# Routing one-hot construction: batched builds on the vector and pool engines with two-slot buffers, scalar engine dropped, placement matmuls unrolled

A Trainium2 kernel in raw Bass, reviewed for correctness before it was run.

## The reference

~~~python
import numpy as np
import jax
import jax.numpy as jnp
def _softmax(x, axis=-1):
    return jax.nn.softmax(x, axis=axis)
def _gelu(x):
    return jax.nn.gelu(x, approximate=True)
def _silu(x):
    return jax.nn.silu(x)
def _sigmoid(x):
    return jax.nn.sigmoid(x)
def _layernorm(x, axis=-1, eps=1e-05):
    m = jnp.mean(x, axis=axis, keepdims=True)
    v = jnp.var(x, axis=axis, keepdims=True)
    return (x - m) / jnp.sqrt(v + eps)
def _scatter_add(tgt, idx, src, axis=0):
    return tgt.at[idx].add(src)
def _segment_sum(src, seg, n):
    return jax.ops.segment_sum(src, seg, n)
kernel_name = 'mk_xattn_ffn_d1_seqx_r4_84614f'
def setup_inputs(seed: int=0):
    np.random.seed(seed)
    _w = jnp.asarray
    def _rec_inputs():
        import jax
        import jax.numpy as jnp
        _rk = jax.random.key(seed)
        x = 7.22e-05 + 1 * jax.random.normal(jax.random.fold_in(_rk, 1), (8, 512, 512), jnp.float32)
        _lenS = 512 - jax.random.randint(jax.random.fold_in(_rk, 7), (8,), 0, max(1, 512 // 4) + 1, jnp.int32)
        _lenS2 = 64 - jax.random.randint(jax.random.fold_in(_rk, 8), (8,), 0, max(1, 64 // 4) + 1, jnp.int32)
        _ctx_512P = jax.random.normal(jax.random.fold_in(_rk, 11), (8, 16, 128), jnp.float32)
        _ctx_512c = jax.random.dirichlet(jax.random.fold_in(_rk, 511), 0.3 * jnp.ones((16,), jnp.float32), (8, 64))
        _ctx_512t = jnp.einsum('bsk,bkd->bsd', _ctx_512c, _ctx_512P)
        _ctx_512t = _ctx_512t * jax.lax.rsqrt(jnp.mean(jnp.square(_ctx_512t)) + 1e-12) * 0.953939
        ctx_512 = -0.000514642 + 1.00011 * (_ctx_512t + 0.3 * jax.random.normal(jax.random.fold_in(_rk, 611), (8, 64, 128), jnp.float32))
        return (x, ctx_512)
    x, ctx_512 = _rec_inputs()
    def _L0_xattn_setup():
        import jax, jax.numpy as jnp
        import numpy as np
        B, S, H, NH, L = (2, 512, 512, 16, 128)
        HD = H // NH
        key = jax.random.key(seed)
        k1, k2, k3, k4, k5 = jax.random.split(key, 5)
        scale = 0.02
        return {'q': jax.random.normal(k1, (B, S, H), dtype=jnp.float32), 'latent_kv': jax.random.normal(k2, (B, S, L), dtype=jnp.float32), 'Wq': jax.random.normal(k3, (H, H), dtype=jnp.float32) * scale, 'Wkv_expand': jax.random.normal(k4, (2 * H, L), dtype=jnp.float32) * scale, 'Wout': jax.random.normal(k5, (H, H), dtype=jnp.float32) * scale}
    _L0_xattn_all = _L0_xattn_setup()
    _L0_xattn_in = {k: v for k, v in _L0_xattn_all.items() if k in ('Wq', 'Wkv_expand', 'Wout')}
    del _L0_xattn_all
    def _L0_ffn_setup():
        import jax, jax.numpy as jnp
        import numpy as np
        H = 512
        E = 8
        K = 2
        I = 256
        NS = 1
        B, S = (2, 512)
        key = jax.random.key(seed)
        ks = jax.random.split(key, 12)
        std = 0.02
        return {'hidden_states': jax.random.normal(ks[0], (B, S, H), dtype=jnp.float32), 'router_w': jax.random.normal(ks[1], (E, H), dtype=jnp.float32) * std, 'wg': jax.random.normal(ks[2], (E, H, I), dtype=jnp.float32) * std, 'wu': jax.random.normal(ks[3], (E, H, I), dtype=jnp.float32) * std, 'wd': jax.random.normal(ks[4], (E, I, H), dtype=jnp.float32) * std, 'sg_w': jax.random.normal(ks[5], (H, I * NS), dtype=jnp.float32) * std, 'sg_b': jnp.zeros((I * NS,), dtype=jnp.float32), 'su_w': jax.random.normal(ks[6], (H, I * NS), dtype=jnp.float32) * std, 'su_b': jnp.zeros((I * NS,), dtype=jnp.float32), 'sd_w': jax.random.normal(ks[7], (I * NS, H), dtype=jnp.float32) * std, 'sd_b': jnp.zeros((H,), dtype=jnp.float32)}
    _L0_ffn_all = _L0_ffn_setup()
    _L0_ffn_in = {k: v for k, v in _L0_ffn_all.items() if k in ('router_w', 'wg', 'wu', 'wd', 'sg_w', 'sg_b', 'su_w', 'su_b', 'sd_w', 'sd_b')}
    del _L0_ffn_all
    return {'x': x, 'ctx_512': ctx_512, 'L0_xattn_Wq': _L0_xattn_in['Wq'], 'L0_xattn_Wkv_expand': _L0_xattn_in['Wkv_expand'], 'L0_xattn_Wout': _L0_xattn_in['Wout'], 'L0_ffn_router_w': _L0_ffn_in['router_w'], 'L0_ffn_wg': _L0_ffn_in['wg'], 'L0_ffn_wu': _L0_ffn_in['wu'], 'L0_ffn_wd': _L0_ffn_in['wd'], 'L0_ffn_sg_w': _L0_ffn_in['sg_w'], 'L0_ffn_sg_b': _L0_ffn_in['sg_b'], 'L0_ffn_su_w': _L0_ffn_in['su_w'], 'L0_ffn_su_b': _L0_ffn_in['su_b'], 'L0_ffn_sd_w': _L0_ffn_in['sd_w'], 'L0_ffn_sd_b': _L0_ffn_in['sd_b']}
def reference(x, ctx_512, L0_xattn_Wq, L0_xattn_Wkv_expand, L0_xattn_Wout, L0_ffn_router_w, L0_ffn_wg, L0_ffn_wu, L0_ffn_wd, L0_ffn_sg_w, L0_ffn_sg_b, L0_ffn_su_w, L0_ffn_su_b, L0_ffn_sd_w, L0_ffn_sd_b):
    import jax
    import jax.numpy as jnp
    def _L0_xattn_ref(q, latent_kv, Wq, Wkv_expand, Wout):
        import jax, jax.numpy as jnp
        import numpy as np
        B, S, H, NH, L = (2, 512, 512, 16, 128)
        HD = H // NH
        b, sq, _ = q.shape
        sk = latent_kv.shape[1]
        qp = q @ Wq.T
        kv = latent_kv @ Wkv_expand.T
        k, v = jnp.split(kv, 2, axis=-1)
        qh = qp.reshape(b, sq, NH, HD).transpose(0, 2, 1, 3)
        kh = k.reshape(b, sk, NH, HD).transpose(0, 2, 1, 3)
        vh = v.reshape(b, sk, NH, HD).transpose(0, 2, 1, 3)
        inv_sqrt_d = 1.0 / jnp.sqrt(jnp.float32(HD))
        scores = jnp.einsum('bhqd,bhkd->bhqk', qh, kh) * inv_sqrt_d
        causal = jnp.tril(jnp.ones((sq, sk), dtype=bool))
        scores = jnp.where(causal, scores, jnp.finfo(scores.dtype).min)
        attn = jax.nn.softmax(scores, axis=-1)
        out = jnp.einsum('bhqk,bhkd->bhqd', attn, vh)
        out = out.transpose(0, 2, 1, 3).reshape(b, sq, H)
        return out @ Wout.T
    def _L0_ffn_ref(hidden_states, router_w, wg, wu, wd, sg_w, sg_b, su_w, su_b, sd_w, sd_b):
        import jax, jax.numpy as jnp
        import numpy as np
        H = 512
        E = 8
        K = 2
        I = 256
        NS = 1
        B, S = (2, 512)
        x = hidden_states.reshape(-1, H)
        T = x.shape[0]
        logits = x @ router_w.T
        scores, top_idx = jax.lax.top_k(logits, K)
        comb = jnp.zeros((T, E), dtype=x.dtype).at[jnp.arange(T)[:, None], top_idx].set(scores)
        g = jnp.einsum('td,edi->eti', x, wg)
        u = jnp.einsum('td,edi->eti', x, wu)
        h = jax.nn.silu(g) * u
        y = jnp.einsum('eti,eid->etd', h, wd)
        moe_out = jnp.einsum('etd,te->td', y, comb)
        se = jax.nn.silu(x @ sg_w + sg_b) * (x @ su_w + su_b) @ sd_w + sd_b
        out = (moe_out + se).reshape(hidden_states.shape)
        return out
    x = x + _L0_xattn_ref(_layernorm(x, axis=-1), ctx_512, L0_xattn_Wq, L0_xattn_Wkv_expand, L0_xattn_Wout)
    x = x + _L0_ffn_ref(_layernorm(x, axis=-1), L0_ffn_router_w, L0_ffn_wg, L0_ffn_wu, L0_ffn_wd, L0_ffn_sg_w, L0_ffn_sg_b, L0_ffn_su_w, L0_ffn_su_b, L0_ffn_sd_w, L0_ffn_sd_b)
    return x
_drawn_inputs = setup_inputs
def setup_inputs(seed=0):
    import zlib
    import numpy as np
    out = dict(_drawn_inputs(seed))
    spreads = {'L0_ffn_sg_b': (0.0, 0.8), 'L0_ffn_su_b': (0.0, 0.8), 'L0_ffn_sd_b': (0.0, 0.1)}
    factors = {'L0_xattn_Wq': 23.894}
    for name, (base, spread) in spreads.items():
        noise = np.random.default_rng([zlib.crc32(name.encode()), seed]).standard_normal(out[name].shape)
        drawn = base * np.exp(spread * noise) if base else spread * noise
        out[name] = jnp.asarray(drawn.astype(out[name].dtype))
    for name, factor in factors.items():
        out[name] = (out[name] * factor).astype(out[name].dtype)
    return out
~~~

## The kernel before

This version passed the check below.

Parts that the change does not touch are left out, as marked.

~~~python
import concourse.bass as bass
from concourse import mybir
from contextlib import ExitStack
F32 = mybir.dt.float32
F16 = mybir.dt.float16
I32 = mybir.dt.int32
U32 = mybir.dt.uint32
ALU = mybir.AluOpType
ACT = mybir.ActivationFunctionType
AX = mybir.AxisListType
P = 128
B, S, H = 8, 512, 512
NH, HD = 16, 32
SK, L = 64, 128
E, I = 8, 256
C = H // P
CI = I // P
PAIRS = NH // 2
HPC = P // HD
TPB = S // P
T = B * S // P
TOKENS = T * P
SLOTS = 2 * T + E - 1
VW = HD + 1
ROW = H + E
EPS = 1e-5
BIG = 3.4e38
FAR = 8192.0
TINY = 2.0 ** -50
SCALE = float(HD) ** -0.5
GU = C * 2 * I
WE = GU + CI * H
PIECE = 512
PIECES = WE // PIECE
W_UP = 2.0 ** 14
X_UP = 2.0 ** 11
P_UP = 2.0 ** 14
KV_UP = 2.0 ** 6
Q_DOWN = 2.0 ** -20
XW = 1.0 / (X_UP * W_UP)
M_CTX, M_WK, M_WV, M_WQ, M_WO, M_GU, M_DOWN, M_BIAS, M_R = range(9)
N_MAG = 9
MAGS = N_MAG - M_WO
(S_K, S_V, S_EXP, S_X1, S_GU, S_HID, S_BASE, S_R, S_TMP, S_TMP2) = range(10)
N_SC = 10
def xattn_moe(nc, x, ctxT, wqT, wkT, wvT, woT, routerT, experts, shared, sh_b, sd_b, out):
    xn_dram = nc.dram_tensor("normed_tokens", [TOKENS, ROW], F32, kind="Internal").ap()
    mag_dram = nc.dram_tensor("magnitudes", [E * P * 3], F32, kind="Internal").ap()
    stack = ExitStack()
    with stack:
        def sb(name, shape, dt=F32):
            return stack.enter_context(nc.sbuf_tensor(name, shape, dt))
        def sem(name):
            return stack.enter_context(nc.semaphore(name))
# ... lines 55 to 119 left out
        TE = T * E
        def scratch(n):
            return kv_store[:, n * TE:(n + 1) * TE]
        (eq, oneh1, oneh2, second, both, totals, ones_te, cum, before, rank_all, selected,
         steps128, rev) = [scratch(n) for n in range(13)]
        te = dict(t=T, e=E)
        xn2_flat = xn2[:, :, :].rearrange("p a h -> p (a h)")
        x_flat = x_in[:, :, :].rearrange("p a h -> p (a h)")
        small = x_flat[:, 0:8 * T]
        picked = x_flat[:, 256:256 + 12 * T].rearrange("p (n k t) -> p n k t", n=6, k=2)
        picked_i = x_flat[:, 640:640 + 4 * T].bitcast(I32).rearrange("p (n k t) -> p n k t", n=2, k=2)
        SE = SLOTS * E
        se_tab = x_flat[:, 768:768 + SE].rearrange("p (s e) -> p s e", e=E)
        iota_e = x_flat[:, 1360:1360 + E]
        e_scales = x_flat[:, 1368:1368 + 3 * E].rearrange("p (n e) -> p n e", n=3)
        tri = xn1[:, 0:P]
        ones_pp = xn1[:, P:2 * P]
        iota_p = xn1[:, 2 * P:3 * P]
        distance = shared_y[:, :].rearrange("p (i q) -> p i q", i=4)
        iota_s = xn1[:, 3 * P:3 * P + SLOTS]
        token_no = small[:, 0:T]
        probs_flat = probs[:, :, :].rearrange("p h k -> p (h k)")
        hot_lo = probs_flat[:, 0:4 * P].bitcast(F16).rearrange("p (n q) -> p n q", n=8)
        hot_hi = probsT[:, :, :, :].rearrange("p v r q -> p (v r q)")[:, 0:8 * SLOTS].rearrange("p (n s) -> p n s", n=8)
        y_scale_at = xn2_flat[:, 0:SE].rearrange("p (s e) -> p s e", e=E)
        at_tabs = [gate_up[:, n * SLOTS:(n + 1) * SLOTS] for n in range(4)]
        gate_scale_at, up_scale_at = at_tabs[0:2]
        gather_at, add_at = [a.bitcast(U32) for a in at_tabs[2:4]]
        expert_of = sb("expert_of", [1, SLOTS], I32)
        gather_now = sb("gather_now", [P, 4], U32)
        add_now = sb("add_now", [P, 2], U32)
        xgT = [xn2T, attnT]
        XG_BANK, GU_BANK, HT_BANK, DOWN_BANK = (0, 4), 1, 2, 3
        y = xy
        attn_flat = attn[:, :, :].rearrange("p h d -> p (h d)")
        silu_g = attn_flat[:, 0:I]
        y_w = sb("y_w", [P, 2, 1])
        y_w_terms = sb("y_w_terms", [P, E])
        psum = stack.enter_context(nc.psum_tensor("psum", [P, 8, 512], F32))
        def bank(n, k=1):
            return psum[:, n:n + k, :].rearrange("p n w -> p (n w)")
        def flat(t4):
            return t4.rearrange("p c q -> p (c q)")
        waits_met = sem("waits_met")
        ctx_in, wq_in, wo_in, wsh_in, bias_in = [sem(n) for n in ("ctx_in", "wq_in", "wo_in", "wsh_in", "bias_in")]
        const_made, const_ready, kv_zeroed = sem("const_made"), sem("const_ready"), sem("kv_zeroed")
# ... lines 166 to 177 left out
        ln_eps = [sem("ln1_eps"), sem("ln2_eps")]
        ln_pow = [sem("ln1_pow"), sem("ln2_pow")]
        ln_rstd = [sem("ln1_rstd"), sem("ln2_rstd")]
        xn1_ready, xn1T_mm, xn1T_hi, xn1T_ready, q_mm, qT_hi, qT_ready = [sem(n) for n in (
            "xn1_ready", "xn1T_mm", "xn1T_hi", "xn1T_ready", "q_mm", "qT_hi", "qT_ready")]
        scores_mm, masked, max_ready, shifted, probs_ready = [sem(n) for n in (
            "scores_mm", "masked", "max_ready", "shifted", "probs_ready")]
        probsT_mm, probsT_hi, probsT_ready, av_mm, recip_ready, attn_ready = [sem(n) for n in (
            "probsT_mm", "probsT_hi", "probsT_ready", "av_mm", "recip_ready", "attn_ready")]
        attnT_mm, attnT_hi, attnT_ready, proj_mm, x1_ready, x1b_ready = [sem(n) for n in (
            "attnT_mm", "attnT_hi", "attnT_ready", "proj_mm", "x1_ready", "x1b_ready")]
        xn2_ready, xn2T_mm, xn2T_hi, xn2T_ready, gu_mm, gu_ready, gu_prod, tanh_ready = [sem(n) for n in (
            "xn2_ready", "xn2T_mm", "xn2T_hi", "xn2T_ready", "gu_mm", "gu_ready", "gu_prod", "tanh_ready")]
        hid_ready, hidT_mm, hidT_hi, logits_ready, hidT_ready, down_mm, shared_ready, base_ready, base_stored = [
            sem(n) for n in ("hid_ready", "hidT_mm", "hidT_hi", "logits_ready", "hidT_ready", "down_mm",
                             "shared_ready", "base_ready", "base_stored")]
        xn2_stored = [sem(f"xn2_stored{i}") for i in range(2)]
        route_const, route_chain, both_ready, rank_mm = [sem(n) for n in (
            "route_const", "route_chain", "both_ready", "rank_mm")]
        places_ready, hot_hi_ready, hot_used, list_ready, distance_ready = [sem(n) for n in (
            "places_ready", "hot_hi_ready", "hot_used", "list_ready", "distance_ready")]
        hot_lo_ready = [sem(n) for n in ("hot_lo_by_vector", "hot_lo_by_pool", "hot_lo_by_scalar")]
        lo_set = sem("lo_set")
        gather_set, add_set = sem("gather_set"), sem("add_set")
        gathered = [sem(f"gathered{i}") for i in range(4)]
        xg_mm, xgT_hi, xgT_ready, egu_mm, silu_ready, ehid_ready, ehidT_mm, ehidT_hi, ehidT_ready = [sem(n) for n in (
            "xg_mm", "xgT_hi", "xgT_ready", "egu_mm", "silu_ready", "ehid_ready", "ehidT_mm", "ehidT_hi",
            "ehidT_ready")]
        edown_mm, y_w_made, y_w_ready, y_ready, y_added = [sem(n) for n in (
            "edown_mm", "y_w_made", "y_w_ready", "y_ready", "y_added")]
        def live(tile):
            return not isinstance(tile, int) or 0 <= tile < T
        def wait(eng, semaphore, value):
            if not isinstance(value, int) or value > 0:
                eng.wait_ge(semaphore, value)
        def plain(eng):
            eng.sem_inc(waits_met, 1)
        def over_tiles(eng, step, behind):
            for b in range(2):
                for j in range(TPB):
# ... lines 218 to 223 left out
        def elive(tile):
            return not isinstance(tile, int) or 0 <= tile < SLOTS
        def over_list(eng, step, behind):
            for q in range(2):
                for j in range(4):
# ... lines 229 to 250 left out
        def _(sp):
            def load_x(b, j):
                tile = TPB * b + j
                wait(sp, x1_ready, tile - 3)
                sp.dma_start(x_in[:, j, 0:H], x[bass.ds(tile * P, P), :]).then_inc(x_loaded[j], 16)
            def load_expert(e):
                sp.dma_start(exp_raw[:, bass.ds(e * WE, WE)],
                             experts[:, bass.ds(e, 1), :].rearrange("p o w -> p (o w)")).then_inc(expert_in, 16)
            def through_dram(e):
                here = mag_dram[bass.ds(e * P * 3, P * 3)]
# ... lines 261 to 263 left out
                sp.dma_start(mag_rows[:, :], here.partition_broadcast(P)).then_inc(e_mags_back, 16)
            def step(b, j):
                tile = TPB * b + j
                t4 = tile - 4
                if live(tile + 1) and not (isinstance(b, int) and (b, j) == (0, 0)):
                    load_x(*((b, j + 1) if j < 3 else (b + 1, 0)))
                if live(t4):
                    sp.wait_ge(logits_ready, 2 * (t4 + 1))
                    sp.dma_start(xn_dram[bass.ds(t4 * P, P), :], xn2[:, j % 2, :]).then_inc(xn2_stored[j % 2], 16)
                e = found(b + 1)
                if j == 0 and isinstance(b, int) and b == 2:
# ... lines 275 to 282 left out
                if live(t4):
                    sp.wait_ge(base_ready, t4 + 1)
                    sp.dma_start(out[bass.ds(t4 * P, P), :], base).then_inc(base_stored, 16)
                if j == 3 and found(b) is not None:
                    through_dram(b)
# ... lines 288 to 311 left out
        def _(pool):
# ... lines 313 to 338 left out
            def low_piece(e, k):
                pool.wait_ge(piece_hi, 2 * (e * PIECES + k + 1))
                plain(pool)
                pool.tensor_tensor(split_piece(e, 1, k), piece[:, :], split_piece(e, 0, k),
                                   ALU.subtract).then_inc(piece_split, 1)
            def step(b, j):
                tile = TPB * b + j
                t3, t4 = tile - 3, tile - 4
# ... lines 347 to 353 left out
                if live(t4):
                    pool.wait_ge(shared_ready, t4 + 1)
                    pool.tensor_tensor(base, base, shared_y[:, :], ALU.add).then_inc(base_ready, 1)
                if live(t3):
                    pool.wait_ge(gu_ready, t3 + 1)
# ... lines 359 to 369 left out
            pool.memset(tri, 1.0).then_inc(route_const, 1)
            pool.memset(ones_pp, 1.0).then_inc(route_const, 1)
            pool.wait_ge(route_const, 1)
            pool.affine_select(out=tri, in_=tri, compare_op=ALU.is_ge, fill=0.0, base=-1,
                               pattern=[[1, P]], channel_multiplier=-1).then_inc(route_const, 1)
            def iota(dst, pattern, base_value, per_partition):
                pool.iota(dst, pattern=pattern, base=base_value, channel_multiplier=per_partition,
                          allow_small_or_imprecise_dtypes=True).then_inc(route_const, 1)
            iota(rev.rearrange("p (t e) -> p t e", **te), [[0, T], [-1, E]], E, 0)
            iota(steps128.rearrange("p (e t) -> p e t", **te), [[0, E], [P, T]], 0, 0)
            iota(iota_p, [[1, P]], 0, 0)
            iota(iota_s, [[1, SLOTS]], 0, 0)
            iota(iota_e, [[1, E]], 0, 0)
            iota(token_no.rearrange("p (h t) -> p h t", h=2), [[0, 2], [P, T // 2]], 1, 1)
            lo_places = picked[:, 3, 0, :]
            lo_now = small[:, T:T + 4]
            def hot_lows(quad):
                if not isinstance(quad, int):
                    pool.wait_ge(hot_lo_ready[1], 3 * quad)
                    plain(pool)
                pool.tensor_copy(lo_now, lo_places[:, bass.ds(4 * quad, 4)]).then_inc(lo_set, 1)
                pool.wait_ge(lo_set, quad + 1)
                for i in range(1, 4):
                    if not isinstance(quad, int):
                        pool.wait_ge(hot_used, 8 * quad + (2 * i - 7))
                    plain(pool)
                    pool.tensor_scalar(hot_lo[:, 2 * i, :], iota_p, lo_now[:, i:i + 1], None, ALU.is_equal
                                       ).then_inc(hot_lo_ready[1], 1)
            pool.wait_ge(places_ready, 1)
            hot_lows(0)
            with pool.Fori(1, T // 4) as quad:
                hot_lows(quad)
            pool.wait_ge(list_ready, 1)
            for i in range(2):
                pool.wait_ge(xn2_stored[i], 16 * T // 2)
            pool.wait_ge(base_stored, 16 * T)
            def gather(tile, ring):
                wait(pool, y_w_ready, tile - 3)
                plain(pool)
                pool.tensor_copy(gather_now[:, ring:ring + 1], gather_at[:, bass.ds(tile, 1)]).then_inc(gather_set, 1)
                pool.wait_ge(gather_set, tile + 1)
                plain(pool)
                pool.indirect_dma_start(x_in[:, ring, :], None, xn_dram,
                                        bass.IndirectOffsetOnAxis(gather_now[:, ring:ring + 1], 0)
                                        ).then_inc(gathered[ring], 16)
            def add(tile, ring):
                plain(pool)
                pool.tensor_copy(add_now[:, ring:ring + 1], add_at[:, bass.ds(tile, 1)]).then_inc(add_set, 1)
                pool.wait_ge(add_set, tile + 1)
                pool.wait_ge(y_ready, tile + 1)
# ... lines 420 to 432 left out
            for t in range(SLOTS // 4 * 4, SLOTS + 6):
                if t < SLOTS:
                    gather(t, t % 4)
                add(t - 6, t % 2)
            pool.wait_ge(y_added, 16 * SLOTS)
        @block.scalar
        def _(act):
            def copy(dst, src, scale, done):
                act.activation(dst, src, ACT.Copy, scale=scale).then_inc(done, 1)
            def first_weights():
                act.wait_ge(scales_ready, 1)
# ... lines 444 to 463 left out
            def high_piece(e, k):
# ... lines 465 to 470 left out
                copy(piece[:, :], raw_piece(e, k), esc_now, piece_hi)
            def step(b, j):
                tile = TPB * b + j
                t1, t2, t3, t4 = [tile - n for n in range(1, 5)]
# ... lines 475 to 485 left out
                if live(t3):
                    act.wait_ge(ln_rstd[1], t3 + 1)
                    wait(act, xn2_stored[(j + 1) % 2], 16 * (TPB // 2 * b + (j - 3) // 2))
                    act.activation(xn2[:, (j + 1) % 2, 0:H], x1, ACT.Identity, bias=rstd[:, 1, 2:3],
                                   scale=rstd[:, 1, 1:2]).then_inc(xn2_ready, 1)
                if live(t1):
                    act.wait_ge(q_mm, t1 + 1)
# ... lines 493 to 513 left out
                if live(tile):
                    act.wait_ge(ln_rstd[0], tile + 1)
                    act.activation(xn1[:, :], x_in[:, j, 0:H], ACT.Identity, bias=rstd[:, 0, 2:3],
                                   scale=rstd[:, 0, 1:2]).then_inc(xn1_ready, 1)
                if live(t2):
                    act.wait_ge(attnT_mm, t2 + 1)
# ... lines 520 to 528 left out
                if live(t3):
                    act.wait_ge(gu_ready, t3 + 1)
                    act.activation(hid[:, :], gate_up[:, 0:I], ACT.Tanh, scale=0.5).then_inc(tanh_ready, 1)
                if live(t1):
                    act.wait_ge(shifted, t1 + 1)
                    act.activation(probs[:, :, :], probs[:, :, :], ACT.Exp, scale=sc[:, S_EXP:S_EXP + 1]).then_inc(probs_ready, 1)
                if first:
                    first_weights()
                    act.wait_ge(k_split, 1)
                    batch_keys(0)
            over_tiles(act, step, 4)
            def estep(q, j):
                t = 4 * q + j
                if elive(t - 3):
                    act.wait_ge(ehidT_mm, t - 2)
                    copy(flat(hidT[:, 0, :, :]), psum[:, HT_BANK, 0:I], 1.0, ehidT_hi)
                if elive(t - 2):
                    act.wait_ge(egu_mm, t - 1)
                    plain(act)
                    act.activation(silu_g, psum[:, GU_BANK, 0:I], ACT.Silu, scale=gate_scale_at[:, bass.ds(t - 2, 1)]
                                   ).then_inc(silu_ready, 1)
                if elive(t):
                    act.wait_ge(xg_mm, t + 1)
                    copy(flat(xgT[j % 2][:, 0, :, :]), bank(XG_BANK[j % 2]), X_UP, xgT_hi)
            def hot_lows(quad):
                wait(act, hot_lo_ready[2], 4 * quad)
                for i in range(4):
                    plain(act)
                    act.activation(distance[:, i, :], iota_p, ACT.Abs, scale=-1.0,
                                   bias=picked[:, 3, 1, bass.ds(4 * quad + i, 1)]).then_inc(distance_ready, 1)
                act.wait_ge(distance_ready, 4 * (quad + 1))
                for i in range(4):
                    if not isinstance(quad, int):
                        act.wait_ge(hot_used, 8 * quad + (2 * i - 6))
                        plain(act)
                    act.activation(hot_lo[:, 2 * i + 1, :], distance[:, i, :], ACT.Relu, scale=-1.0,
                                   bias=ones_pp[:, 0:1]).then_inc(hot_lo_ready[2], 1)
            act.wait_ge(places_ready, 1)
            hot_lows(0)
            with act.Fori(1, T // 4) as quad:
                hot_lows(quad)
            act.wait_ge(list_ready, 1)
            over_list(act, estep, 3)
        @block.vector
        def _(dve):
            links = [0]
            def link(ins):
                links[0] += 1
                ins.then_inc(scale_chain, 1)
                dve.wait_ge(scale_chain, links[0])
            def magnitude(col, src):
                dve.tensor_reduce(mags[:, col:col + 1], src, AX.X, ALU.max, apply_absolute_value=True).then_inc(mags_ready, 1)
            def powers(a, z, group):
                n = z - a
                dve.wait_ge(mags_turned, group)
                link(dve.tensor_reduce(mag_max[0:n, group - 1:group], psum[0:n, 6, 0:P], AX.X, ALU.max))
                dve.tensor_scalar(mag_diag[0:n, group - 1, 0:n], ident[0:n, 0:n], mag_max[0:n, group - 1:group], None,
                                  ALU.mult).then_inc(diag_ready, 1)
# ... lines 587 to 592 left out
            def col(table, n):
                return table[:, n:n + 1]
            def low(dst, src, scale, high, done):
                dve.scalar_tensor_tensor(dst, src, scale, high, ALU.mult, ALU.subtract).then_inc(done, 1)
            def first_weights():
                dve.wait_ge(ctx_in, 64)
# ... lines 599 to 660 left out
            def expert_magnitudes(e, n):
# ... lines 662 to 666 left out
                dve.tensor_reduce(emag[:, n:n + 1], exp_raw[:, bass.ds(e * WE + start, size)], AX.X, ALU.max,
                                  apply_absolute_value=True).then_inc(e_mags, 1)
            def expert_scales(e):
                steps = [0]
# ... lines 671 to 683 left out
                dve.tensor_scalar(esc[:, bass.ds(e, 1), :].rearrange("p o n -> p (o n)"), i2, W_UP, None, ALU.mult
                                  ).then_inc(e_scales_ready, 1)
            def step(b, j):
                tile = TPB * b + j
                t1, t2, t3, t4 = [tile - n for n in range(1, 5)]
# ... lines 689 to 802 left out
            link(dve.tensor_tensor(by_te(rank_all), by_te(rank), by_et(before).rearrange("p e t -> p t e"), ALU.add))
            n_tiles, t_cum, t_before, ones_e = [small[:, 3 * T + 8 * n:3 * T + 8 * n + E] for n in range(4)]
            link(dve.tensor_tensor(by_et(eq), by_et(cum)[:, :, T - 1:T].to_broadcast([P, E, T]), by_et(steps128), ALU.is_gt))
            link(dve.tensor_reduce(n_tiles, by_et(eq), AX.X, ALU.add))
            link(dve.memset(ones_e, 1.0))
            link(dve.tensor_tensor_scan(t_cum, ones_e, n_tiles, 0.0, ALU.mult, ALU.add))
            link(dve.tensor_tensor(t_before, t_cum, n_tiles, ALU.subtract))
            within, first, lo, hi = [picked[:, n, :, :] for n in (1, 2, 3, 4)]
            for k, oneh in enumerate((oneh1, oneh2)):
                link(dve.tensor_tensor(selected, oneh, rank_all, ALU.mult))
                link(dve.tensor_reduce(within[:, k, :], by_te(selected), AX.X, ALU.add))
                link(dve.tensor_tensor(by_te(selected), by_te(oneh), t_before[:, None, :].to_broadcast([P, T, E]), ALU.mult))
                link(dve.tensor_reduce(first[:, k, :], by_te(selected), AX.X, ALU.add))
            link(dve.tensor_copy(picked_i[:, 0, :, :], within))
            link(dve.tensor_scalar(picked_i[:, 1, :, :], picked_i[:, 0, :, :], P - 1, None, ALU.bitwise_and))
            link(dve.tensor_copy(lo, picked_i[:, 1, :, :]))
            link(dve.tensor_scalar(picked_i[:, 1, :, :], picked_i[:, 0, :, :], 7, None, ALU.arith_shift_right))
            link(dve.tensor_copy(hi, picked_i[:, 1, :, :]))
            def hot_high(t, k, n):
                at_t = bass.ds(t, 1)
                dve.tensor_scalar(hot_hi[:, n, :], iota_s, hi[:, k, at_t], token_no[:, at_t], ALU.is_equal,
                                  ALU.mult).then_inc(hot_hi_ready, 1)
                if n == 0:
                    dve.tensor_scalar(hot_lo[:, n, :], iota_p, lo[:, k, at_t], None, ALU.is_equal).then_inc(hot_lo_ready[0], 1)
            link(dve.tensor_tensor(hi, hi, first, ALU.add))
            dve.sem_inc(places_ready, 1)
            for t in range(4):
                for k in range(2):
                    hot_high(t, k, 2 * t + k)
            with dve.Fori(1, T // 4) as quad:
                for i in range(4):
                    for k in range(2):
                        dve.wait_ge(hot_used, 8 * quad + (2 * i + k - 7))
                        hot_high(4 * quad + i, k, 2 * i + k)
            exp_f = small[:, 4 * T:4 * T + SLOTS]
            def over_slots(a):
                return a[:, None, :].to_broadcast([P, SLOTS, E])
            link(dve.tensor_tensor(se_tab, over_slots(t_cum), iota_s[:, :, None].to_broadcast([P, SLOTS, E]), ALU.is_le))
            link(dve.tensor_reduce(exp_f, se_tab, AX.X, ALU.add))
            link(dve.tensor_scalar(exp_f, exp_f, float(E - 1), None, ALU.min))
            dve.tensor_copy(expert_of[:, :], exp_f[0:1, :])
            p_gu, p_d, i_gu = epow[:, :, 0], epow[:, :, 1], einv[:, :, 0]
            link(dve.tensor_scalar(e_scales[:, 0, :], p_gu, XW, None, ALU.mult))
            link(dve.tensor_scalar(e_scales[:, 1, :], i_gu, XW * 2.0 ** -5, None, ALU.mult))
            link(dve.scalar_tensor_tensor(e_scales[:, 2, :], p_gu, 2.0 ** 5 / W_UP, p_gu, ALU.mult, ALU.mult))
            link(dve.tensor_tensor(e_scales[:, 2, :], e_scales[:, 2, :], p_d, ALU.mult))
            one_expert = y_scale_at
            for i in range(2):
                dve.wait_ge(xn2_stored[i], 16 * T // 2)
            link(dve.tensor_tensor(one_expert, over_slots(iota_e), exp_f[:, :, None].to_broadcast([P, SLOTS, E]), ALU.is_equal))
            for n, tab in enumerate((gate_scale_at, up_scale_at)):
                link(dve.tensor_tensor(se_tab, one_expert, over_slots(e_scales[:, n, :]), ALU.mult))
                link(dve.tensor_reduce(tab, se_tab, AX.X, ALU.add))
            link(dve.tensor_tensor(y_scale_at, one_expert, over_slots(e_scales[:, 2, :]), ALU.mult))
            dve.wait_ge(hot_used, 2 * T)
            halves = [psum[:, 1, 0:SLOTS], psum[:, 2, 0:SLOTS]]
            fl = [hid[:, n * SLOTS:(n + 1) * SLOTS] for n in range(3)]
            link(dve.tensor_scalar(fl[0], halves[1], 0.0, TOKENS / 2.0, ALU.is_gt, ALU.mult))
            link(dve.tensor_tensor(fl[0], fl[0], halves[1], ALU.add))
            link(dve.tensor_tensor(fl[0], fl[0], halves[0], ALU.add))
            link(dve.tensor_scalar(fl[1], fl[0], 1.0, 0.0, ALU.subtract, ALU.max))
            link(dve.tensor_copy(gather_at, fl[1]))
            link(dve.tensor_scalar(fl[2], fl[0], 0.0, FAR, ALU.is_equal, ALU.mult))
            link(dve.tensor_tensor(fl[2], fl[2], fl[1], ALU.add))
            dve.tensor_copy(add_at, fl[2]).then_inc(list_ready, 1)
            def estep(q, j):
                t = 4 * q + j
# ... lines 870 to 890 left out
                if elive(t):
                    dve.wait_ge(xgT_hi, t + 1)
                    low(flat(xgT[j % 2][:, 1, :, :]), bank(XG_BANK[j % 2]), X_UP, flat(xgT[j % 2][:, 0, :, :]), xgT_ready)
            dve.wait_ge(list_ready, 1)
            dve.wait_ge(base_stored, 16 * T)
            over_list(dve, estep, 4)
        @block.tensor
        def _(pe):
            def transposes(dst, src, n, done):
                for c in range(n):
                    last = pe.transpose(dst[:, c * P:(c + 1) * P], src[:, c * P:(c + 1) * P], ident[:, :])
                last.then_inc(done, 1)
            PASSES = ((0, 0), (0, 1), (1, 0))
            def product(dst, lhsT, rhs, n, done=None):
                for c in range(n):
                    for a, z in PASSES:
                        last = pe.matmul(dst, lhsT(a, c), rhs(z, c), start=(c == 0 and a == z == 0),
                                         stop=(c == n - 1 and a == 1))
                if done is not None:
                    last.then_inc(done, 1)
            def chunks(t4):
                return lambda v, c: t4[:, v, c, :]
            def columns(w, width, first=0):
                return lambda v, c: w[:, v, first + c * width:first + (c + 1) * width]
            def spread_magnitudes(a, z):
                n = z - a
                pe.wait_ge(mags_ready, z)
                pe.transpose(psum[0:n, 6, 0:P], mags[:, a:z], ident[:, :]).then_inc(mags_turned, 1)
                pe.wait_ge(diag_ready, 1 if a == 0 else 2)
                pe.matmul(psum[:, 6, P:P + n], ones_rows[0:n, :], mag_diag[0:n, 0 if a == 0 else 1, 0:n],
                          start=True, stop=True).then_inc(mags_spread, 1)
            def values(b):
                pe.matmul(bank((4 + b) % 8), ctx_sb[:, b, :, :].rearrange("p d k -> p (d k)"), wv_sb,
                          start=True, stop=True).then_inc(v_mm, 1)
            def first_products():
                pe.wait_ge(ctx_in, 4 * 16)
                for c in range(C):
                    last = pe.matmul(psum[:, c, :].rearrange("p (b k) -> p b k", b=B), wk_sb[:, c * P:(c + 1) * P],
                                     ctx_sb[:, :, 0, :], start=True, stop=True)
                last.then_inc(k_mm, 1)
                spread_magnitudes(0, M_WO)
                pe.wait_ge(scales_ready, 1)
# ... lines 933 to 939 left out
            pe.wait_ge(const_ready, 3)
            def step(b, j):
                tile = TPB * b + j
                t1, t2, t3, t4 = [tile - n for n in range(1, 5)]
# ... lines 944 to 947 left out
                if live(t1):
                    pe.wait_ge(xn1T_ready, t1 + 1)
                    wait(pe, x1_ready, t3 + 1 if live(t3) else 0)
                    if isinstance(t1, int) and t1 == 0:
                        pe.wait_ge(wq_split, 1)
                    for o in range(C):
                        for c in range(C):
                            for a, z in PASSES:
                                last = pe.matmul(psum[:, 5, o * P:(o + 1) * P],
                                                 w_q[:, a, c * H + o * P:c * H + (o + 1) * P], xn1T[:, z, c, :],
                                                 start=(c == 0 and a == z == 0), stop=(c == C - 1 and a == 1))
                    last.then_inc(q_mm, 1)
                if isinstance(b, int) and (b, j) == (0, 2):
                    spread_magnitudes(M_WO, N_MAG)
                if live(t2):
# ... lines 963 to 965 left out
                    for r in range(PAIRS):
                        dst = psum[:, r // 4, (r % 4) * 2 * VW:(r % 4 + 1) * 2 * VW]
                        for a, z in PASSES:
                            last = pe.matmul(dst, probsT[:, a, r, :], v_bd[:, z, r, :, :].rearrange("p h w -> p (h w)"),
                                             start=(a == z == 0), stop=(a == 1))
                    last.then_inc(av_mm, 1)
                if live(t4):
                    pe.wait_ge(hidT_ready, t4 + 1)
                    wait(pe, xn1T_ready, t1 + 1 if live(t1) else T)
                    product(bank(7), chunks(hidT), columns(w_sh, H, GU), CI, down_mm)
                if live(t3):
# ... lines 977 to 979 left out
                if live(t1):
# ... lines 981 to 986 left out
                    for c in range(C):
                        dst = psum[:, 2 + c // 2, (c % 2) * 2 * P:(c % 2) * 2 * P + 2 * P]
                        for a, z in PASSES:
                            last = pe.matmul(dst, qT[:, a, c, :], k_bd[:, z, c, :, :].rearrange("p h k -> p (h k)"),
                                             start=(a == z == 0), stop=(a == 1))
                    last.then_inc(scores_mm, 1)
                if live(t2):
                    pe.wait_ge(attn_ready, t2 + 1)
                    wait(pe, hidT_ready, t4 + 1 if live(t4) else 0)
                    transposes(bank(4), attn_flat, C, attnT_mm)
                if live(t3):
# ... lines 998 to 1001 left out
                if live(tile):
                    pe.wait_ge(xn1_ready, tile + 1)
                    wait(pe, shared_ready, t4 + 1 if live(t4) else 0)
                    transposes(bank(7), xn1[:, :], C, xn1T_mm)
                if live(t2):
                    pe.wait_ge(attnT_ready, t2 + 1)
                    wait(pe, qT_ready, t1 + 1 if live(t1) else T)
                    if isinstance(t2, int) and t2 == 0:
                        pe.wait_ge(wo_split, 1)
                    product(bank(5), chunks(attnT), columns(w_o, H), C, proj_mm)
                if live(t3):
                    pe.wait_ge(hid_ready, t3 + 1)
                    wait(pe, attnT_ready, t2 + 1 if live(t2) else T)
                    product(psum[:, 4, I:I + E], chunks(xn2T), columns(w_r, E), C)
                    transposes(psum[:, 4, :], hid, CI, hidT_mm)
                if isinstance(b, int) and (b, j) == (0, 0):
                    first_products()
            over_tiles(pe, step, 4)
            pe.wait_ge(both_ready, 1)
            pe.wait_ge(route_const, 3)
            pe.wait_ge(attn_ready, T)
            pe.matmul(psum[:, 0, 0:TE], tri, both, start=True, stop=True)
            pe.matmul(psum[:, 0, TE:2 * TE], ones_pp, both, start=True, stop=True).then_inc(rank_mm, 1)
            def place(quad, i, k, half, first, last):
                n = 2 * i + k
                pe.wait_ge(hot_hi_ready, 8 * quad + (n + 1))
                if k == 1:
                    pe.wait_ge(hot_lo_ready[2], 4 * quad + (i + 1))
                elif i == 0:
                    pe.wait_ge(hot_lo_ready[0], quad + 1)
                else:
                    pe.wait_ge(hot_lo_ready[1], 3 * quad + i)
                pe.matmul(psum[:, 1 + half, 0:SLOTS], hot_lo[:, n, :], hot_hi[:, n, :], start=first,
                          stop=last).then_inc(hot_used, 1)
            pe.wait_ge(places_ready, 1)
            for half in range(2):
                def quad_of(quad, first=False, last=False):
                    for i in range(4):
                        for k in range(2):
                            place(quad, i, k, half, first and i + k == 0, last and i + k == 4)
                quads = T // 8
                quad_of(half * quads, first=True)
                with pe.Fori(half * quads + 1, half * quads + quads - 1) as quad:
                    quad_of(quad)
                quad_of(half * quads + quads - 1, last=True)
            def expert_weights(e, width, first=0):
                return lambda v, c: w_exp[:, bass.ds(e, 1), v, first + c * width:first + (c + 1) * width].rearrange(
                    "p o w -> p (o w)")
            def estep(q, j):
                t = 4 * q + j
                if elive(t - 2):
                    e_gu = pe.value_load(expert_of[0:1, bass.ds(t - 2, 1)], min_val=0, max_val=E - 1)
                if elive(t - 3):
                    e_down = pe.value_load(expert_of[0:1, bass.ds(t - 3, 1)], min_val=0, max_val=E - 1)
                    pe.wait_ge(ehid_ready, t - 2)
                    wait(pe, ehidT_ready, t - 3)
                    transposes(bank(HT_BANK), hid, CI, ehidT_mm)
# ... lines 1059 to 1065 left out
                if elive(t - 3):
                    pe.wait_ge(ehidT_ready, t - 2)
                    wait(pe, y_ready, t - 3)
                    product(bank(DOWN_BANK), chunks(hidT), expert_weights(e_down, H, GU), CI, edown_mm)
            pe.wait_ge(list_ready, 1)
            pe.wait_ge(piece_split, E * PIECES)
            over_list(pe, estep, 3)
def kernel(**inputs):
# ... lines 1074 to 1099 left out
    args = [nc.dram_tensor(n, v.shape, mybir.dt.from_np(v.dtype), kind="ExternalInput").ap() for n, v in arrays.items()]
    out = nc.dram_tensor("out", [TOKENS, H], F32, kind="ExternalOutput").ap()
# ... lines 1102 to 1105 left out
~~~

## The change

The stage that turns each token's expert rank into a slot list builds its one-hot matrices four tiles and both expert choices at a time, in place of one small instruction per tile and choice. The vector engine compares the slot and position iotas with the broadcast `hi` and `lo`. The pool engine multiplies the slot one-hots by the token number, and the tensor engine accumulates eight matmuls per quad. Every buffer has two slots, so the three engines overlap with one semaphore step per quad, and the scalar engine leaves this stage.

~~~diff
--- before.py
+++ after.py
@@ -134,14 +134,15 @@
         e_scales = x_flat[:, 1368:1368 + 3 * E].rearrange("p (n e) -> p n e", n=3)
         tri = xn1[:, 0:P]
         ones_pp = xn1[:, P:2 * P]
         iota_p = xn1[:, 2 * P:3 * P]
-        distance = shared_y[:, :].rearrange("p (i q) -> p i q", i=4)
         iota_s = xn1[:, 3 * P:3 * P + SLOTS]
         token_no = small[:, 0:T]
         probs_flat = probs[:, :, :].rearrange("p h k -> p (h k)")
-        hot_lo = probs_flat[:, 0:4 * P].bitcast(F16).rearrange("p (n q) -> p n q", n=8)
-        hot_hi = probsT[:, :, :, :].rearrange("p v r q -> p (v r q)")[:, 0:8 * SLOTS].rearrange("p (n s) -> p n s", n=8)
+        QUADS = T // 4
+        hot_lo = probs_flat.bitcast(F16).rearrange("p (n k i q) -> p n k i q", n=2, k=2, i=4)
+        hot_at, hot_hi = [a[:, 0:16 * SLOTS].rearrange("p (n k i s) -> p n k i s", n=2, k=2, i=4) for a in (
+            kv_store[:, 13 * TE:13 * TE + 8 * SLOTS].bitcast(F16), probsT[:, :, :, :].rearrange("p v r q -> p (v r q)"))]
         y_scale_at = xn2_flat[:, 0:SE].rearrange("p (s e) -> p s e", e=E)
         at_tabs = [gate_up[:, n * SLOTS:(n + 1) * SLOTS] for n in range(4)]
         gate_scale_at, up_scale_at = at_tabs[0:2]
         gather_at, add_at = [a.bitcast(U32) for a in at_tabs[2:4]]
@@ -193,12 +194,10 @@
                              "shared_ready", "base_ready", "base_stored")]
         xn2_stored = [sem(f"xn2_stored{i}") for i in range(2)]
         route_const, route_chain, both_ready, rank_mm = [sem(n) for n in (
             "route_const", "route_chain", "both_ready", "rank_mm")]
-        places_ready, hot_hi_ready, hot_used, list_ready, distance_ready = [sem(n) for n in (
-            "places_ready", "hot_hi_ready", "hot_used", "list_ready", "distance_ready")]
-        hot_lo_ready = [sem(n) for n in ("hot_lo_by_vector", "hot_lo_by_pool", "hot_lo_by_scalar")]
-        lo_set = sem("lo_set")
+        hot_at_ready, hot_lo_ready, hot_hi_ready, hot_used, list_ready = [sem(n) for n in (
+            "hot_at_ready", "hot_lo_ready", "hot_hi_ready", "hot_used", "list_ready")]
         gather_set, add_set = sem("gather_set"), sem("add_set")
         gathered = [sem(f"gathered{i}") for i in range(4)]
         xg_mm, xgT_hi, xgT_ready, egu_mm, silu_ready, ehid_ready, ehidT_mm, ehidT_hi, ehidT_ready = [sem(n) for n in (
             "xg_mm", "xgT_hi", "xgT_ready", "egu_mm", "silu_ready", "ehid_ready", "ehidT_mm", "ehidT_hi",
@@ -380,26 +379,22 @@
             iota(iota_p, [[1, P]], 0, 0)
             iota(iota_s, [[1, SLOTS]], 0, 0)
             iota(iota_e, [[1, E]], 0, 0)
             iota(token_no.rearrange("p (h t) -> p h t", h=2), [[0, 2], [P, T // 2]], 1, 1)
-            lo_places = picked[:, 3, 0, :]
-            lo_now = small[:, T:T + 4]
-            def hot_lows(quad):
+            def over_quads(step):
+                for n in range(2):
+                    step(n, n)
+                with pool.Fori(1, QUADS // 2) as two:
+                    for n in range(2):
+                        step(2 * two + n, n)
+            def number(quad, n):
+                pool.wait_ge(hot_at_ready, quad + 1)
                 if not isinstance(quad, int):
-                    pool.wait_ge(hot_lo_ready[1], 3 * quad)
-                    plain(pool)
-                pool.tensor_copy(lo_now, lo_places[:, bass.ds(4 * quad, 4)]).then_inc(lo_set, 1)
-                pool.wait_ge(lo_set, quad + 1)
-                for i in range(1, 4):
-                    if not isinstance(quad, int):
-                        pool.wait_ge(hot_used, 8 * quad + (2 * i - 7))
-                    plain(pool)
-                    pool.tensor_scalar(hot_lo[:, 2 * i, :], iota_p, lo_now[:, i:i + 1], None, ALU.is_equal
-                                       ).then_inc(hot_lo_ready[1], 1)
-            pool.wait_ge(places_ready, 1)
-            hot_lows(0)
-            with pool.Fori(1, T // 4) as quad:
-                hot_lows(quad)
+                    pool.wait_ge(hot_used, quad - 1)
+                plain(pool)
+                pool.tensor_tensor(hot_hi[:, n], hot_at[:, n], token_no[:, None, bass.ds(4 * quad, 4), None].to_broadcast(
+                    [P, 2, 4, SLOTS]), ALU.mult).then_inc(hot_hi_ready, 1)
+            over_quads(number)
             pool.wait_ge(list_ready, 1)
             for i in range(2):
                 pool.wait_ge(xn2_stored[i], 16 * T // 2)
             pool.wait_ge(base_stored, 16 * T)
@@ -549,25 +544,8 @@
                                    ).then_inc(silu_ready, 1)
                 if elive(t):
                     act.wait_ge(xg_mm, t + 1)
                     copy(flat(xgT[j % 2][:, 0, :, :]), bank(XG_BANK[j % 2]), X_UP, xgT_hi)
-            def hot_lows(quad):
-                wait(act, hot_lo_ready[2], 4 * quad)
-                for i in range(4):
-                    plain(act)
-                    act.activation(distance[:, i, :], iota_p, ACT.Abs, scale=-1.0,
-                                   bias=picked[:, 3, 1, bass.ds(4 * quad + i, 1)]).then_inc(distance_ready, 1)
-                act.wait_ge(distance_ready, 4 * (quad + 1))
-                for i in range(4):
-                    if not isinstance(quad, int):
-                        act.wait_ge(hot_used, 8 * quad + (2 * i - 6))
-                        plain(act)
-                    act.activation(hot_lo[:, 2 * i + 1, :], distance[:, i, :], ACT.Relu, scale=-1.0,
-                                   bias=ones_pp[:, 0:1]).then_inc(hot_lo_ready[2], 1)
-            act.wait_ge(places_ready, 1)
-            hot_lows(0)
-            with act.Fori(1, T // 4) as quad:
-                hot_lows(quad)
             act.wait_ge(list_ready, 1)
             over_list(act, estep, 3)
         @block.vector
         def _(dve):
@@ -817,24 +795,23 @@
             link(dve.tensor_scalar(picked_i[:, 1, :, :], picked_i[:, 0, :, :], P - 1, None, ALU.bitwise_and))
             link(dve.tensor_copy(lo, picked_i[:, 1, :, :]))
             link(dve.tensor_scalar(picked_i[:, 1, :, :], picked_i[:, 0, :, :], 7, None, ALU.arith_shift_right))
             link(dve.tensor_copy(hi, picked_i[:, 1, :, :]))
-            def hot_high(t, k, n):
-                at_t = bass.ds(t, 1)
-                dve.tensor_scalar(hot_hi[:, n, :], iota_s, hi[:, k, at_t], token_no[:, at_t], ALU.is_equal,
-                                  ALU.mult).then_inc(hot_hi_ready, 1)
-                if n == 0:
-                    dve.tensor_scalar(hot_lo[:, n, :], iota_p, lo[:, k, at_t], None, ALU.is_equal).then_inc(hot_lo_ready[0], 1)
             link(dve.tensor_tensor(hi, hi, first, ALU.add))
-            dve.sem_inc(places_ready, 1)
-            for t in range(4):
-                for k in range(2):
-                    hot_high(t, k, 2 * t + k)
-            with dve.Fori(1, T // 4) as quad:
-                for i in range(4):
-                    for k in range(2):
-                        dve.wait_ge(hot_used, 8 * quad + (2 * i + k - 7))
-                        hot_high(4 * quad + i, k, 2 * i + k)
+            def hot(quad, n):
+                at_t = bass.ds(4 * quad, 4)
+                if not isinstance(quad, int):
+                    dve.wait_ge(hot_hi_ready, quad - 1)
+                    dve.wait_ge(hot_used, quad - 1)
+                plain(dve)
+                for dst, nos, place, size, done in ((hot_at, iota_s, hi, SLOTS, hot_at_ready), (hot_lo, iota_p, lo, P, hot_lo_ready)):
+                    dve.tensor_tensor(dst[:, n], nos[:, None, None, :].to_broadcast([P, 2, 4, size]),
+                                      place[:, :, at_t, None].to_broadcast([P, 2, 4, size]), ALU.is_equal).then_inc(done, 1)
+            for n in range(2):
+                hot(n, n)
+            with dve.Fori(1, QUADS // 2) as two:
+                for n in range(2):
+                    hot(2 * two + n, n)
             exp_f = small[:, 4 * T:4 * T + SLOTS]
             def over_slots(a):
                 return a[:, None, :].to_broadcast([P, SLOTS, E])
             link(dve.tensor_tensor(se_tab, over_slots(t_cum), iota_s[:, :, None].to_broadcast([P, SLOTS, E]), ALU.is_le))
@@ -853,9 +830,9 @@
             for n, tab in enumerate((gate_scale_at, up_scale_at)):
                 link(dve.tensor_tensor(se_tab, one_expert, over_slots(e_scales[:, n, :]), ALU.mult))
                 link(dve.tensor_reduce(tab, se_tab, AX.X, ALU.add))
             link(dve.tensor_tensor(y_scale_at, one_expert, over_slots(e_scales[:, 2, :]), ALU.mult))
-            dve.wait_ge(hot_used, 2 * T)
+            dve.wait_ge(hot_used, QUADS)
             halves = [psum[:, 1, 0:SLOTS], psum[:, 2, 0:SLOTS]]
             fl = [hid[:, n * SLOTS:(n + 1) * SLOTS] for n in range(3)]
             link(dve.tensor_scalar(fl[0], halves[1], 0.0, TOKENS / 2.0, ALU.is_gt, ALU.mult))
             link(dve.tensor_tensor(fl[0], fl[0], halves[1], ALU.add))
@@ -1021,30 +998,18 @@
             pe.wait_ge(route_const, 3)
             pe.wait_ge(attn_ready, T)
             pe.matmul(psum[:, 0, 0:TE], tri, both, start=True, stop=True)
             pe.matmul(psum[:, 0, TE:2 * TE], ones_pp, both, start=True, stop=True).then_inc(rank_mm, 1)
-            def place(quad, i, k, half, first, last):
-                n = 2 * i + k
-                pe.wait_ge(hot_hi_ready, 8 * quad + (n + 1))
-                if k == 1:
-                    pe.wait_ge(hot_lo_ready[2], 4 * quad + (i + 1))
-                elif i == 0:
-                    pe.wait_ge(hot_lo_ready[0], quad + 1)
-                else:
-                    pe.wait_ge(hot_lo_ready[1], 3 * quad + i)
-                pe.matmul(psum[:, 1 + half, 0:SLOTS], hot_lo[:, n, :], hot_hi[:, n, :], start=first,
-                          stop=last).then_inc(hot_used, 1)
-            pe.wait_ge(places_ready, 1)
-            for half in range(2):
-                def quad_of(quad, first=False, last=False):
+            for quad in range(QUADS):
+                half, n = quad // (QUADS // 2), quad % 2
+                pe.wait_ge(hot_lo_ready, quad + 1)
+                pe.wait_ge(hot_hi_ready, quad + 1)
+                for k in range(2):
                     for i in range(4):
-                        for k in range(2):
-                            place(quad, i, k, half, first and i + k == 0, last and i + k == 4)
-                quads = T // 8
-                quad_of(half * quads, first=True)
-                with pe.Fori(half * quads + 1, half * quads + quads - 1) as quad:
-                    quad_of(quad)
-                quad_of(half * quads + quads - 1, last=True)
+                        last = pe.matmul(psum[:, 1 + half, 0:SLOTS], hot_lo[:, n, k, i, :], hot_hi[:, n, k, i, :],
+                                         start=(quad % (QUADS // 2) == k == i == 0),
+                                         stop=(quad % (QUADS // 2) == QUADS // 2 - 1 and (k, i) == (1, 3)))
+                last.then_inc(hot_used, 1)
             def expert_weights(e, width, first=0):
                 return lambda v, c: w_exp[:, bass.ds(e, 1), v, first + c * width:first + (c + 1) * width].rearrange(
                     "p o w -> p (o w)")
             def estep(q, j):
~~~

## The check

The check is the build for the chip, then a run in the instruction-level simulator with its race detector on. The run must end, and the outputs must be finite and agree with the reference within bounds. The ways it can end:

A. it passes
B. a data race: two accesses to the same memory (SBUF, PSUM or DRAM) that nothing orders, a PSUM bank conflict among them
C. a semaphore race: a wait that different increments can meet, or an increment or clear that is not ordered with a wait and can change what the wait sees
D. deadlock or hang: instructions wait on each other for ever, whether the build finds the cycle, the simulator stops, or the run times out
E. NaN or inf turns up in an output or on the way
F. wrong values: finite, but they differ from the reference by more than the check allows
G. a read of memory that was never written or still holds another tile's data, or an access out of bounds
H. the build refuses the kernel: no space, an operand or instruction that the hardware rules do not allow, or a check of the builder such as low-precision accumulation
I. the chip stops the program with an error

## The review, before the run

Constants: T = 32, E = 8, SLOTS = 71, TE = 256, QUADS = 8.

**Buffer sizes.** `hot_lo` takes all of `probs`: 16·64 = 1024 fp32, or 2048 fp16, which equals 2·2·4·128. `hot_hi` takes 16·71 = 1136 of the 2048 fp16 in `probsT`. `hot_at` takes `kv_store` columns 3328 to 3896, that is 568 fp32 or 1136 fp16. It starts where the thirteen `scratch` tables end, so it overlaps none of them. The declaration of `kv_store` is not shown. Split K and V for eight batches need at least about 4096 fp32 columns, so 3896 should fit. This place deserves the least trust, and too small a store would be refused at build.

**First writes into reused memory.**
- The vector engine writes `hot_at` and `hot_lo` after its last attention tile. By then it has consumed the results of the score and attention-value matmuls, which stand behind the K/V copies and the reads of `probs`.
- Pool now writes `probsT`, but only after `pool.wait_ge(hot_at_ready, quad + 1)`. It therefore inherits everything the vector engine had waited for.

**Counts.**
- Quads 0 and 1 are static, and `Fori(1, QUADS // 2)` gives `two` = 1..3, so quads 2..7. Each of the four `hot_*` semaphores gets eight increments from a single engine.
- `hot_at[n]` is rewritten at quad q after `hot_hi_ready >= q-1`, so Pool has finished quad q−2 in that slot.
- `hot_lo[n]` and `hot_hi[n]` are rewritten after `hot_used >= q-1`, so the matmuls of quad q−2 are complete.
- The tensor engine waits for q+1 on both `hot_lo_ready` and `hot_hi_ready`. The final `dve.wait_ge(hot_used, QUADS)` matches eight increments.

**Deadlock.** Quads 0 and 1 need no freed slot. Every later wait looks two quads back, so there is no cycle.

**Accumulation.** `quad % (QUADS // 2) == k == i == 0` is true only for the first matmul of quads 0 and 4. Stop falls on (k, i) = (1, 3) of quads 3 and 7, which is the last matmul in issue order. Banks 1 and 2 each hold one group. The vector engine reads them after all eight increments.

**Dropped `places_ready` and scalar-engine increments.** The tensor engine now first enters bank 1 behind `hot_lo_ready`, which the vector engine raises later than the old `places_ready`. The old chain also put the scalar engine before `hot_used`. Its visible copies from PSUM are high halves that a vector low-half step follows. Its tanh result feeds the hidden product. The stores of xn2 are waited for explicitly. No ordering appears to have rested only on the removed increments.

**Constants from Pool.** `token_no` is written and now read by Pool. The older vector code read it too, so the unchanged wait on `route_const` covers it, and the route back through `hot_at_ready` orders Pool's own read. `exp_f` (columns 128..199) and `se_tab` (768..1336) miss `token_no` (0..32) and `picked` (256..640) while Pool still works. The gathers that overwrite `x_in` come after `list_ready`, hence after all Pool products and matmuls.

**Shapes.**
- `place[:, :, at_t, None]` gives steps 32, 1, 0 over 2, 4 and the width. That is three free dimensions, within the three-pattern tensor_tensor layout.
- The iota broadcasts and the token broadcast have the same form.
- Pool mixing fp16 and fp32 inputs with an fp16 output already occurs in `low_piece`.
- Register offsets and computed wait values follow existing uses, and all operands start at partition 0.

**Numerics.** Token numbers reach 1 + 127 + 15·128 = 2048, which is exact in fp16. The second half still gains TOKENS/2. One-hots are exact, and each (lo, hi) place receives at most one token. `is_equal` on integral fp32 gives the same values as the former relu of distance.

**`plain(dve)`.** It only raises `waits_met`, on which no shown line waits.

Chances: A 0.88, B 0.03, C 0.01, D 0.015, E 0.005, F 0.015, G 0.015, H 0.025, I 0.005.

Forecast: A

## The result

The version passed the check.

## Why

The pass covers the whole changed version: the build, the race detector and the comparison of values. Why each place holds is read from the code below. No variant with a line removed was run.

**Slot reuse.** Slot `n` holds quads of one parity, so quad q may overwrite only what quad q−2 left. In the loops `two` runs over 1..3, which gives quads 2 to 7.
- Before writing, the vector engine executes `dve.wait_ge(hot_used, quad - 1)`. The tensor engine raises `hot_used` once per quad, on the last of eight matmuls. At quad 2 the value 1 therefore means that quad 0 is finished.
- This wait carries most of the ordering. The matmuls of quad q−2 had themselves waited for `hot_hi_ready`, so Pool had already read that `hot_at` slot.
- Pool's wait on `hot_at_ready` likewise inherits the vector engine's wait, so `hot_hi` is protected by it too.
- The separate `hot_hi_ready` wait and Pool's own `hot_used` wait state the same order again.
- Had the vector engine waited for `quad - 2`, it could rewrite `hot_lo` under the matmuls of quad q−2, and Pool's own wait would not have saved that buffer. Not run.

**Counts.** Each of `hot_at_ready`, `hot_lo_ready`, `hot_hi_ready` and `hot_used` gets eight increments from one engine. The tensor engine waits for `quad + 1` on both operands, and `dve.wait_ge(hot_used, QUADS)` asks for eight. Leaving the old `2 * T` = 64 there would have waited for ever. Not run.

**Accumulation.** The loop order became k outside, i inside. `quad % (QUADS // 2) == k == i == 0` holds once in quad 0 and once in quad 4, so banks 1 and 2 each start one group. Leaving `k` out of that test would have started again at k = 1 in quads 0 and 4 and dropped the first four products of each. Not run.

**Bank entry.** `places_ready` is gone. `pe.wait_ge(attn_ready, T)` still stands before the placement matmuls, and `hot_lo_ready` comes from the vector engine after its earlier work. The vector engine reads the two halves only after all eight quads.

**Numbers.** `token_no` repeats over the two halves of the tiles: its `iota` has pattern `[[0, 2], [P, T // 2]]` and base 1. The largest value is 1 + 127 + 15·128 = 2048, and fp16 holds every integer up to there. `TOKENS / 2.0` restores the second half afterwards. Numbering all 32 tiles straight through would have reached 4096, and odd numbers above 2048 would have been rounded. Not run.

**Larger footprint.** `hot_lo` now covers all 1024 fp32 columns of `probs`, `hot_hi` covers 1136 elements of `probsT`, and `hot_at` extends this stage's use of `kv_store` from column 3328 to column 3896. The build and the race detector accepted all three.

**What the evidence does not settle.** The declaration of `kv_store` and the vector engine's attention steps are left out. The pass shows that the store is large enough and that its earlier readers are ordered, but the lines that do so cannot be quoted. It also does not say whether the change is faster.

## On a chip

The pass says nothing of time on a chip. The Trainium skill's page "SBUF — State Buffer" says a vector instruction with two SBUF inputs contends with a GpSimd instruction that reads SBUF, which is the pairing used here, so the new overlap may be partly serial. No chip run is shown.

## The review in hindsight

The forecast was right. The deciding step was the count per quad: eight increments from one engine on each semaphore, reuse waits that look two quads back, and a tensor engine that waits for both operands. The fp16 bound of 2048 and the single start per bank closed the questions of value.

The review rests `hot_at` on the `hot_hi_ready` wait, and `hot_lo` and `hot_hi` on `hot_used >= q-1`. That is right. It did not add that the order for `hot_at` and `hot_hi` also follows from the vector engine's `dve.wait_ge(hot_used, quad - 1)`, through the tensor engine's wait on `hot_hi_ready` and Pool's wait on `hot_at_ready`. For the removed `places_ready` it named only `hot_lo_ready`, although the visible `pe.wait_ge(attn_ready, T)` also stands before those matmuls.

It gave the least trust to the size of `kv_store`, which is fair because the declaration is left out. The pass settles that the slice was accepted.

## What to carry to other kernels

When many small steps become one batched step, recount every semaphore in the new unit, including the final wait that drains the stage. With two slots, check that each rewrite waits for the last reader of two steps back, and follow the waits through the other engines to find the one that carries the order. When the order of accumulating matmuls changes, re-derive which one starts and which one stops each bank's group. When one-hot products carry indices in fp16, bound the largest index.
